# A change to a kernel

A Trainium2 kernel in raw Bass. Each change is traced through the code before it is run; then its result is given, and at the end why.

## The inputs

From the reference program:

~~~python
kernel_name = 'mk_conv_attn_hybrid_d2_conv_nchw1024_r4_29b6e8'
~~~

The reference program's inputs, by name, type and shape:

~~~text
x: float32 [16, 256, 14, 14]
L0_conv_w1: float32 [64, 256, 1, 1]
L0_conv_b1: float32 [64]
L0_conv_g1: float32 [64]
L0_conv_be1: float32 [64]
L0_conv_w2: float32 [64, 64, 3, 3]
L0_conv_b2: float32 [64]
L0_conv_g2: float32 [64]
L0_conv_be2: float32 [64]
L0_conv_w3: float32 [256, 64, 1, 1]
L0_conv_b3: float32 [256]
L0_conv_g3: float32 [256]
L0_conv_be3: float32 [256]
L0_conv_residual_scale: float32 [1]
L1_attn_w_qkv: float32 [256, 768]
L1_attn_w_out: float32 [256, 256]
L1_attn_b_out: float32 [256]
L1_ffn_gate_w: float32 [256, 8]
L1_ffn_gate_b: float32 [8]
L1_ffn_w1: float32 [8, 256, 1024]
L1_ffn_b1: float32 [8, 1024]
L1_ffn_w2: float32 [8, 1024, 256]
L1_ffn_b2: float32 [8, 256]
~~~

## The kernel

This version passes the check below. Parts that the changes do not touch are left out, as marked.

~~~python
from contextlib import ExitStack
import concourse.bass as bass
from concourse import mybir
F32 = mybir.dt.float32
I32 = mybir.dt.int32
FR = mybir.dt.float32r
U32 = mybir.dt.uint32
ALU = mybir.AluOpType
ACT = mybir.ActivationFunctionType
X = mybir.AxisListType.X
B, C, HW, SIDE = 16, 256, 196, 14
TOKENS = B * HW
MID = 64
HALF = HW // 2
TILES = B * 2
CHUNKS = 8
CW = 2 * HW
HEADS, DH = 16, 16
E, FF = 8, 1024
BN_EPS = LN_EPS = 1e-5
COLS = -(-TOKENS // 128)
NONE = E * COLS
ROW = C + E
SLOTS = (2 * TOKENS - E) // 128 + E
W1HI, W1LO, W2HI, W2LO = 0, 2 * FF, 4 * FF, 6 * FF
WSET = 8 * FF
BSET = FF + C
UNITS = 2 * E
UW = 2 * FF
EARLY = 4
LAG = {"in": 0, "norm": 1, "qkv": 2, "soft": 3, "ctx": 4, "out": 5, "norm2": 6}
STEPS = {
# ... lines 33 to 47 left out
ROUTE_LAG = 8
SLOTS_A = B + 9
HOT_LAG = 11
POOL_HALVES = 14
RING = 6
def after(stage, engine, name, i):
    steps = STEPS[stage][engine]
    return i * len(steps) + steps.index(name) + 1
def moe_block(nc, x, w1t, w2t, w3t, norms, res_scale, wqkv, wout, bout, gate_w, gate_b, ew1, ew2, eb, out):
    split_w = nc.dram_tensor("split_weights", [E, 128, 2, 2 * UW], F32, kind="Internal").ap()
    norm_rows = nc.dram_tensor("normalised_rows", [TOKENS + 128, ROW], F32, kind="Internal").ap()
    ctx = ExitStack()
    with ctx:
        def sb(name, shape, dt=F32):
            return ctx.enter_context(nc.sbuf_tensor(name, shape, dt))
        def sem(name):
            return ctx.enter_context(nc.semaphore(name))
# ... lines 65 to 122 left out
        meta = sb("meta", [128, 2])
        raw = [wset[:, a * 3 * UW:a * 3 * UW + UW].bitcast(F32) for a in range(2)]
        part_hi = [wset[:, a * 3 * UW + UW:a * 3 * UW + 2 * UW] for a in range(2)]
        part_lo = [wset[:, a * 3 * UW + 2 * UW:(a + 1) * 3 * UW] for a in range(2)]
        with ExitStack() as scope:
            def mem(name, shape, dt=F32):
                return scope.enter_context(nc.sbuf_tensor(name, shape, dt))
            pad = mem("pad", [128, B * 256], FR)
            mid2 = mem("mid2", [128, TOKENS], FR)
            relu = mem("relu", [128, 2, CW])
            w1s = mem("w1s", [128, 2, 128])
            w2s = mem("w2s", [128, 9, MID])
            w2h = mem("w2h", [128, 9, 2, MID], FR)
            w2l = mem("w2l", [128, 9, 2, MID], FR)
            w3s = mem("w3s", [128, C])
            w3h = mem("w3h", [128, C], FR)
            w3l = mem("w3l", [128, C], FR)
            padrow = scope.enter_context(nc.sbuf_tensor("padrow", [128, ROW], F32))
        with ExitStack() as scope:
            def mem(name, shape):
                return scope.enter_context(nc.sbuf_tensor(name, shape, F32))
            rows = mem("rows", [HALF, RING, 2, ROW])
            tc = mem("tc", [128, 2, 2, HW])
            xh = mem("xh", [HALF, 2, 2, C])
            qe = mem("qe", [HALF, 2, 2 * C])
            qn = mem("qn", [HALF, 2, 2 * C])
            ek = mem("ek", [128, 2, 2, HW])
            vT = mem("vT", [128, 3, 2, HW])
            ekt = mem("ekt", [HALF, 2, 2, C])
            cT = mem("cT", [128, 2, 2, 128])
            pr = mem("pr", [128, 2, 2, C])
            xT2 = mem("xT2", [128, 2, 2, HW])
        xrTh = sb("xrTh", [128, 2, C], FR)
        xrTl = sb("xrTl", [128, 2, C], FR)
        hb = sb("hb", [128, 2, FF])
        hTh = sb("hTh", [128, 2, FF], FR)
        hTl = sb("hTl", [128, 2, FF], FR)
        table_pad = sb("table_pad", [128, NONE + 1])
        yb = sb("yb", [128, 2, C])
        ys = sb("ys", [128, 2, C])
        ps = ctx.enter_context(nc.psum_tensor("ps", [128, 8, 512], F32))
        psT, psX, psQ, psK, psV = (ps[:, n, :] for n in range(5))
        psE, psC, psL = ps[:, 5, :], ps[:, 6, :], ps[:, 7, :]
        s_x = [sem(f"x_loaded{q}") for q in range(4)]
        s_w1 = sem("conv1_weights_loaded")
        s_wc = sem("conv_weights_loaded")
        s_wa = sem("attention_weights_loaded")
        s_const = sem("constants_built")
        s_conv = sem("conv_products")
        s_cst = sem("conv_stats")
        s_fin = sem("conv_coefficients")
        s_ca = sem("conv_applied")
        s_wh = sem("conv_weights_leading")
        s_wl = sem("conv_weights_rest")
        s_ph = sem("conv_input_leading")
        s_pl = sem("conv_input_rest")
        s_pp = sem("conv_input_rest_by_pool")
        s_sp = sem("softplus_steps")
        S = {st: {en: sem(f"{st}_steps_of_{en}") for en in STEPS[st]} for st in STEPS}
        s_rows = [sem(f"normalised_rows_written{a}") for a in range(RING // 2)]
        s_hrow = sem("one_hot_rows")
        s_hcol = sem("one_hot_columns")
        s_tmm = sem("table_products")
        s_tadd = sem("table_added")
        s_ids = sem("row_numbers_picked")
        s_kept = sem("row_numbers_kept")
        s_res = sem("residual_written")
        s_padw = sem("padding_written")
        s_cntp = sem("counts_summed")
        s_tab = sem("table_steps")
        s_raw = [sem(f"matrix_loaded{a}") for a in range(2)]
        s_hi = sem("leading_part_made")
        s_lo = sem("rest_made")
        s_split = [sem(f"matrix_split{a}") for a in range(2)]
        s_w = sem("expert_weights_loaded")
        s_xr = [sem(f"rows_loaded{p}") for p in range(2)]
        s_ws = sem("weight_picked")
        s_meta = sem("row_ends_kept")
        s_eT = sem("rows_turned")
        s_xhi = sem("turned_rows_leading")
        s_xlo = sem("turned_rows_rest")
        s_h = sem("hidden_products")
        s_hb = sem("hidden_biased")
        s_ge = sem("hidden_activated")
        s_hT = sem("hidden_turned")
        s_hhi = sem("turned_hidden_leading")
        s_hlo = sem("turned_hidden_rest")
        s_yp = sem("expert_products")
        s_y1 = sem("expert_biased")
        s_y = sem("expert_rows_ready")
        s_add = sem("rows_added")
        s_go = sem("adding_may_start")
        ps_chunk = lambda c, n=128: ps[0:n, c, 0:CW]
        block = ctx.enter_context(nc.Block())
        def wait_for(eng, stage, engine, name, i):
            if i >= 0:
                eng.wait_ge(S[stage][engine], after(stage, engine, name, i))
        def hot_rows(eng, q, between=None):
            g, k = q // 2, q % 2
            wait_for(eng, "route", "vec", "places", g)
            if q:
                eng.wait_ge(s_tmm, q)
            for t in range(4):
                eng.tensor_scalar(hot_row[:, t, :], iotf[0:HALF, 0:128], place[:, g % 2, 1, k, t:t + 1], None,
                                  ALU.is_equal).then_inc(s_hrow, 1)
                if between:
                    between()
        def hot_cols(eng, q, between=None):
            g, k = q // 2, q % 2
            wait_for(eng, "route", "vec", "places", g)
            if q:
                eng.wait_ge(s_tmm, q)
            for t in range(4):
                eng.tensor_scalar(hot_col[:, t, :], iotf[0:HALF, :], place[:, g % 2, 0, k, t:t + 1],
                                  tokid[:, 4 * g + t:4 * g + t + 1], ALU.is_equal, ALU.mult).then_inc(s_hcol, 1)
                if between:
                    between()
        @block.sync
        def _(sp):
            for q in range(4):
                for k in range(2):
                    sp.dma_start(img[:, 4 * q:4 * q + 4, k * HW:(k + 1) * HW],
                                 x[4 * q:4 * q + 4, k * 128:(k + 1) * 128, :].rearrange("b p n -> p b n")
                                 ).then_inc(s_x[q], 16)
                if q == 0:
                    for m in range(2):
                        sp.dma_start(w1s[:, :, m * MID:(m + 1) * MID],
                                     w1t.rearrange("(k p) m -> p k m", p=128)).then_inc(s_w1, 16)
            sp.dma_start(vecs[:, :, :, :], norms).then_inc(s_wc, 16)
            for h in range(2):
                part = slice(h * MID, (h + 1) * MID)
                sp.dma_start(w2s[part, :, :], w2t.rearrange("y x i o -> i (y x) o")).then_inc(s_wc, 16)
                sp.dma_start(w3s[part, :], w3t).then_inc(s_wc, 16)
            sp.dma_start(rs[:, 0:1], res_scale.rearrange("(a b) -> a b", a=1).to_broadcast([128, 1])).then_inc(s_wc, 16)
            def load_matrix(u):
                if u >= 2:
                    sp.wait_ge(s_lo, u - 1)
                src = ew1[u // 2] if u % 2 == 0 else ew2[u // 2]
                sp.dma_start(raw[u % 2].rearrange("p (k f) -> p k f", k=2 if u % 2 == 0 else 8),
                             src.rearrange("(k p) f -> p k f", p=128)).then_inc(s_raw[u % 2], 16)
            def store_parts(u):
                sp.wait_ge(s_hi, u + 1)
                sp.wait_ge(s_lo, u + 1)
                sp.dma_start(split_w[u // 2, :, u % 2, :],
                             wset[:, (u % 2) * 3 * UW + UW:(u % 2 + 1) * 3 * UW].bitcast(F32)).then_inc(s_split[u % 2], 16)
            load_matrix(0)
            load_matrix(1)
            sp.dma_start(wq[:, :, :], wqkv.rearrange("(k p) n -> p k n", p=128)).then_inc(s_wa, 16)
            sp.dma_start(wo[:, :, :], wout.rearrange("(k p) n -> p k n", p=128)).then_inc(s_wa, 16)
            sp.dma_start(gw[:, :, :], gate_w.rearrange("(k p) n -> p k n", p=128)).then_inc(s_wa, 16)
            for j in range(2):
                sp.dma_start(bo2[:, j, :], bout.rearrange("(a n) -> a n", a=1).to_broadcast([HALF, C])).then_inc(s_wa, 16)
            for j in range(4):
                sp.dma_start(gb[:, j, :], gate_b.rearrange("(a n) -> a n", a=1).to_broadcast([HALF, E])).then_inc(s_wa, 16)
            def load_part(e, n):
                p, w = e % 2, WSET // WPARTS
                if n or e:
                    sp.wait_ge(s_w, LOAD_E * e + 16 * n)
                if n < WPARTS:
                    sp.dma_start(wset[:, p * WSET + n * w:p * WSET + (n + 1) * w].bitcast(F32),
                                 split_w[e].rearrange("p m n -> p (m n)")[:, n * w:(n + 1) * w]).then_inc(s_w, 16)
                else:
                    sp.dma_start(bset[:, p * BSET:(p + 1) * BSET],
                                 eb[e:e + 1, :].to_broadcast([128, BSET])).then_inc(s_w, 16)
            def load_expert(e):
                for n in range(WPARTS + 1):
                    load_part(e, n)
            sp.wait_ge(s_const, NCONST)
            sp.dma_start(norm_rows[TOKENS:TOKENS + 128, :], padrow[:, :]).then_inc(s_padw, 16)
            sp.dma_start(out[TOKENS:TOKENS + 128, :], padrow[:, 0:C]).then_inc(s_padw, 16)
            def split_step(u):
                store_parts(u)
                if u + 2 < UNITS:
                    load_matrix(u + 2)
            for u in range(EARLY):
                split_step(u)
            for n in range(SLOTS_A):
                if n + EARLY < UNITS:
                    split_step(n + EARLY)
                i = n - LAG["out"]
                if 0 <= i < B:
                    wait_for(sp, "out", "vec", "add", i)
                    sp.dma_start(out[i * HW:(i + 1) * HW, :].rearrange("(j p) d -> p j d", p=HALF),
                                 img[0:HALF, i, 0:2 * C].rearrange("p (j d) -> p j d", j=2)).then_inc(s_res, 16)
                if n > ROUTE_LAG and n % 2:
                    g = (n - ROUTE_LAG) // 2
                    wait_for(sp, "route", "vec", "scale", g)
                    wait_for(sp, "norm2", "act", "norm1", 2 * g + 1)
                    at = (2 * g) % RING
                    sp.dma_start(norm_rows[2 * g * HW:(2 * g + 2) * HW, :].rearrange("(j p) d -> p j d", p=HALF),
                                 rows[:, at:at + 2, :, :].rearrange("p i j d -> p (i j) d")
                                 ).then_inc(s_rows[g % (RING // 2)], 16)
                if n == UNITS - EARLY:
                    for a in range(2):
                        sp.wait_ge(s_split[a], 16 * UNITS // 2)
                if UNITS - EARLY <= n <= UNITS - EARLY + WPARTS:
                    load_part(0, n - UNITS + EARLY)
            load_expert(1)
            sp.wait_ge(s_tab, TAB_STEPS)
            ends = [sp.value_load(last_tile[0:1, e - 2:e - 1], min_val=1, max_val=SLOTS) for e in range(2, E)]
            for e in range(2, E):
                sp.wait_ge(s_y1, ends[e - 2])
                load_expert(e)
        @block.gpsimd
        def _(pool):
            count = [0]
            def built(ins):
                ins.then_inc(s_const, 1)
                count[0] += 1
                pool.wait_ge(s_const, count[0])
# ... lines 333 to 336 left out
            built(pool.memset(lt[:, :, :], 1.0))
            built(pool.iota(tokid_i[:, :], pattern=[[HALF, TILES]], base=1, channel_multiplier=1))
            built(pool.iota(iot, pattern=[[1, NONE]], base=0, channel_multiplier=0))
            built(pool.affine_select(out=ident[:, :], in_=ident[:, :], compare_op=ALU.not_equal, fill=1.0,
                                     base=0, pattern=[[-1, 128]], channel_multiplier=1))
            built(pool.affine_select(out=upper[:, :], in_=upper[:, :], compare_op=ALU.is_gt, fill=0.0,
                                     base=0, pattern=[[1, HALF]], channel_multiplier=-1))
            hv = heads[:, :].rearrange("p (h d) -> p h d", d=DH)
            built(pool.affine_select(out=hv, in_=hv, compare_op=ALU.is_ge, fill=0.0,
                                     base=0, pattern=[[-DH, 8], [0, DH]], channel_multiplier=1))
            built(pool.affine_select(out=hv, in_=hv, compare_op=ALU.is_ge, fill=0.0,
                                     base=DH - 1, pattern=[[DH, 8], [0, DH]], channel_multiplier=-1))
            built(pool.affine_select(out=lt[:, :, :], in_=lt[:, :, :], compare_op=ALU.is_ge, fill=0.0,
                                     base=0, pattern=[[1, E], [-1, E]], channel_multiplier=0))
            built(pool.iota(cnti[:, :], pattern=[[0, E]], base=TOKENS + 1, channel_multiplier=1))
            built(pool.tensor_copy(spare[:, :], cnti[:, 0:1]))
            built(pool.tensor_copy(tokid[:, :], tokid_i[:, :]))
            built(pool.tensor_copy(iotf[:, :], iot))
            built(pool.memset(table[:, :], 0.0))
            for j in range(4):
                built(pool.tensor_copy(expert_id[:, j, :], iot[0:HALF, 0:E]))
            for j in range(4):
                built(pool.tensor_scalar(expert_row[:, j, :], expert_id[:, j, :], float(128 * COLS), None, ALU.mult))
            assert count[0] == NCONST
            def split_rest(u):
                a = u % 2
                pool.wait_ge(s_hi, u + 1)
                pool.tensor_tensor(part_lo[a], raw[a], part_hi[a].bitcast(F32), ALU.subtract).then_inc(s_lo, 1)
            pool.wait_ge(s_wh, 2)
            pool.tensor_tensor(w2l[:, :, :, :], w2s[:, :, :].unsqueeze(2).to_broadcast([128, 9, 2, MID]),
                               w2h[:, :, :, :].bitcast(F32), ALU.subtract).then_inc(s_wl, 1)
            pool.tensor_tensor(w3l[:, :], w3s[:, :], w3h[:, :].bitcast(F32), ALU.subtract).then_inc(s_wl, 1)
            for u in range(2):
                split_rest(u)
            pool.wait_ge(s_lo, 2)
            for c in range(1, CHUNKS, 2):
                pool.wait_ge(s_ph, CHUNKS + c + 1)
                pool.wait_ge(s_ca, CHUNKS + c + 1)
                at = mid2[MID:128, c * CW:(c + 1) * CW]
                pool.tensor_tensor(at, relu[MID:128, c % 2, :], at.bitcast(F32), ALU.subtract).then_inc(s_pp, 1)
            pool.wait_ge(s_pp, CHUNKS // 2)
            for u in range(2, EARLY):
                split_rest(u)
            def norm_bias(i):
                wait_for(pool, "norm", "act", "norm1", i)
                t = img[0:HALF, i, 0:2 * C]
                pool.tensor_tensor(t, t, bo2[:, :, :].rearrange("p j d -> p (j d)"), ALU.add).then_inc(S["norm"]["pool"], 1)
            def soft_q(i):
                p = i % 2
                wait_for(pool, "soft", "vec", "qrec", i)
                wait_for(pool, "ctx", "pe", "ctx", i - 2)
                pool.tensor_tensor(qn[:, p, :].rearrange("p (g d) -> p g d", d=DH),
                                   qe[:, p, :].rearrange("p (g d) -> p g d", d=DH),
                                   qr[:, p, 2, :].unsqueeze(2).to_broadcast([HALF, 2 * HEADS, DH]),
                                   ALU.mult).then_inc(S["soft"]["pool"], 1)
            pool.wait_ge(s_wa, 9 * 16)
            for n in range(SLOTS_A):
                if 0 <= n - HOT_LAG < POOL_HALVES:
                    hot_cols(pool, n - HOT_LAG)
                if 0 <= n - LAG["norm"] < B:
                    norm_bias(n - LAG["norm"])
                if 0 <= n - LAG["soft"] < B:
                    soft_q(n - LAG["soft"])
                if n + EARLY < UNITS:
                    split_rest(n + EARLY)
            pool.wait_ge(s_res, 16 * B)
            for a in range(RING // 2):
                pool.wait_ge(s_rows[a], 16 * len(range(a, B // 2, RING // 2)))
            pool.wait_ge(s_padw, 32)
            def gather(i, r):
                pool.wait_ge(s_ids, i + 1)
                if not isinstance(i, int) or i >= 2:
                    pool.wait_ge(s_meta, i - 1)
                    pool.wait_ge(s_eT, i - 1)
                    pool.sem_inc(s_go, 1)
                pool.indirect_dma_start(xr[:, r % 2, :], None, norm_rows,
                                        bass.IndirectOffsetOnAxis(ids[:, r % 4, :], 0)).then_inc(s_xr[r % 2], 16)
            def add_rows(i, r):
                pool.wait_ge(s_y, i + 1)
                pool.wait_ge(s_kept, i + 1)
                if not isinstance(i, int) or i >= 1:
                    pool.wait_ge(s_add, i * 16)
                pool.sem_inc(s_go, 1)
                pool.indirect_dma_start(out, bass.IndirectOffsetOnAxis(ids_add[:, r % 2, :], 0), ys[:, r % 2, :], None,
                                        compute_op=ALU.add).then_inc(s_add, 16)
            def pool_slot(m, r):
                if not isinstance(m, int) or m + 1 < SLOTS:
                    gather(m + 1, r + 1)
                if not isinstance(m, int) or 0 <= m - 2 < SLOTS:
                    add_rows(m - 2, r + 2)
            gather(0, 0)
            for m in range(4):
                pool_slot(m, m)
            with pool.Fori(0, SLOTS // 8 - 1) as g:
                for r in range(8):
                    pool_slot(8 * g + 4 + r, r)
            for m in range(SLOTS - 4, SLOTS + 2):
                pool_slot(m, m % 4)
            pool.wait_ge(s_add, 16 * SLOTS)
        @block.scalar
        def _(act):
            def split_leading(u):
                a = u % 2
                act.wait_ge(s_raw[a], 16 * (u // 2 + 1))
                if u >= 2:
                    act.wait_ge(s_split[a], 16 * (u // 2))
                act.copy(part_hi[a], raw[a]).then_inc(s_hi, 1)
            act.wait_ge(s_wc, 16 * NCW)
            act.copy(w2h[:, :, :, :], w2s[:, :, :].unsqueeze(2).to_broadcast([128, 9, 2, MID])).then_inc(s_wh, 1)
            act.copy(w3h[:, :], w3s[:, :]).then_inc(s_wh, 1)
            for u in range(2):
                split_leading(u)
            def apply(layer, c):
                if layer == 0 and c >= 2:
                    act.wait_ge(s_pl, c - 1)
                elif layer == 1 and c < 2:
                    act.wait_ge(s_pl, CHUNKS - 1 + c)
                elif layer == 1 and c % 2:
                    act.wait_ge(s_pp, c // 2)
                elif layer == 1:
                    act.wait_ge(s_pl, CHUNKS + c // 2)
                act.activation(relu[:, c % 2, :], ps_chunk(c), ACT.Relu, bias=coef[:, layer, 1, 0:1],
                               scale=coef[:, layer, 0, 0:1]).then_inc(s_ca, 1)
            act.wait_ge(s_fin, 1)
            for c in range(CHUNKS):
                apply(0, c)
            act.wait_ge(s_sp, 1)
            act.activation(rs[:, 2:3], rs[:, 1:2], ACT.Exp, scale=-1.0).then_inc(s_sp, 1)
# ... lines 465 to 476 left out
            def in_relu(i):
                p = i % 2
                for k in range(2):
                    wait_for(act, "in", "vec", f"mix{k}", i)
                    act.activation(tc[:, p, k, :], tc[:, p, k, :], ACT.Relu,
                                   bias=coef[:, 2, 1, k:k + 1]).then_inc(S["in"]["act"], 1)
            def in_keep(i):
                wait_for(act, "in", "pe", "turn", i)
                act.copy(img[0:HALF, i, 0:2 * C], psT[0:HALF, :]).then_inc(S["in"]["act"], 1)
            def normalise(stage, which, i, n, out):
                act.wait_ge(S["root"]["vec"], n * len(STEPS["root"]["vec"]))
                for j in range(2):
                    act.activation(out[j], img[0:HALF, i, j * C:(j + 1) * C], ACT.Identity,
                                   scale=sm[:, n % 2, 1, which, j:j + 1],
                                   bias=sm[:, n % 2, 3, which, j:j + 1]).then_inc(S[stage]["act"], 1)
            def norm_norm(i, n):
                wait_for(act, "norm", "pe", "xT", i - 2)
                normalise("norm", 0, i, n, [xh[:, i % 2, j, :] for j in range(2)])
            def norm2_norm(i, n):
                if i >= RING:
                    g = (i - RING) // 2
                    act.wait_ge(s_rows[g % (RING // 2)], 16 * (g // (RING // 2) + 1))
                normalise("norm2", 1, i, n, [rows[:, i % RING, j, 0:C] for j in range(2)])
            def norm_xT(i):
                wait_for(act, "norm", "pe", "xT", i)
                wait_for(act, "qkv", "pe", "k", i - 2)
                act.copy(xT[:, i % 2, :, :].rearrange("p k n -> p (k n)"), psX[:, 0:CW]).then_inc(S["norm"]["act"], 1)
            def soft_v(i):
                wait_for(act, "qkv", "pe", "v", i)
                wait_for(act, "out", "pe", "out", i - 3)
                act.copy(vT[:, i % 3, :, :].rearrange("p k n -> p (k n)"), psV[:, 0:CW]).then_inc(S["soft"]["act"], 1)
# ... lines 508 to 516 left out
            def soft_kT(i):
                p = i % 2
                wait_for(act, "soft", "pe", "kT", i)
                wait_for(act, "ctx", "pe", "ctx", i - 2)
                act.copy(ekt[:, p, :, :].rearrange("p j d -> p (j d)"), psE[0:HALF, :]).then_inc(S["soft"]["act"], 1)
            def ctx_proj(i):
                wait_for(act, "ctx", "pe", "proj", i)
                wait_for(act, "out", "pe", "out", i - 2)
                act.copy(pr[:, i % 2, :, :].rearrange("p k d -> p (k d)"), psE[:, :]).then_inc(S["ctx"]["act"], 1)
            def norm2_xT(i):
                wait_for(act, "norm2", "pe", "xT", i)
                wait_for(act, "norm2", "pe", "logits", i - 2)
                act.copy(xT2[:, i % 2, :, :].rearrange("p k n -> p (k n)"), psL[:, 0:CW]).then_inc(S["norm2"]["act"], 1)
            def route_exp(g):
                wait_for(act, "route", "vec", "sub", g)
                act.activation(rt[:, 0], rt[:, 0], ACT.Exp).then_inc(S["route"]["act"], 1)
            for n in range(SLOTS_A):
# ... lines 534 to 538 left out
                if n >= ROUTE_LAG and n % 2 == 0 and (n - ROUTE_LAG) // 2 < B // 2:
                    route_exp((n - ROUTE_LAG) // 2)
                if n + EARLY < UNITS:
                    split_leading(n + EARLY)
                for stage, do in (("norm", norm_xT), ("norm2", norm2_xT)):
                    if 0 <= n - LAG[stage] < B:
# ... lines 545 to 547 left out
            def pick_ids(i, r):
                column = act.value_load(tbi[0:1, 1, bass.ds(i, 1)], min_val=0, max_val=NONE)
                act.copy(ids[:, r % 4, :], table_ids[:, bass.ds(column, 1)]).then_inc(s_ids, 1)
            def keep_ids(i, r):
                act.wait_ge(s_ids, i + 1)
                if not isinstance(i, int) or i >= 2:
                    act.wait_ge(s_add, 16 * i - 16)
                act.copy(ids_add[:, r % 2, :], ids[:, r % 4, :]).then_inc(s_kept, 1)
            def turned(i, p):
                act.wait_ge(s_eT, i + 1)
                act.copy(xrTh[:, p, :], ps[:, 0, 0:C]).then_inc(s_xhi, 1)
            def gelu(i, p):
                for h in range(2):
                    act.wait_ge(s_hb, 2 * i + h + 1)
                    act.activation(hb[:, p, h * 512:(h + 1) * 512], hb[:, p, h * 512:(h + 1) * 512],
                                   ACT.Gelu).then_inc(s_ge, 1)
            def turned_hidden(i, p):
                for h in range(2):
                    act.wait_ge(s_hT, 2 * i + h + 1)
                    act.copy(hTh[:, p, h * 512:(h + 1) * 512], ps[:, 3 + h, :]).then_inc(s_hhi, 1)
# ... lines 568 to 591 left out
        def _(pe):
# ... lines 593 to 611 left out
            for c in range(CHUNKS):
                for h in range(2):
                    n = 2 * c + h
                    pe.wait_ge(s_ca, CHUNKS + n + 1 if n < 8 else 2 * CHUNKS + n - 7)
                    if c % 2:
                        pe.wait_ge(s_pp, c // 2 + 1)
                    else:
                        pe.wait_ge(s_pl, CHUNKS + c // 2 + 1)
                    for k, w in enumerate((w3h, w3l)):
# ... lines 621 to 683 left out
            def ctx_proj(i):
                p = i % 2
                wait_for(pe, "ctx", "vec", "ctx1", i)
                wait_for(pe, "soft", "act", "kT", min(i + 1, B - 1))
                for h in range(2):
                    last = pe.matmul(psE[:, h * C:(h + 1) * C], cT[:, p, h, :], wo[:, h, :], start=True, stop=True)
                last.then_inc(S["ctx"]["pe"], 1)
            def out_out(i):
                wait_for(pe, "ctx", "act", "proj", i)
                for j in range(2):
                    for h in range(2):
                        last = pe.matmul(psC[0:HALF, j * C:(j + 1) * C], vT[:, i % 3, h, j * HALF:(j + 1) * HALF],
                                         pr[:, i % 2, h, :], start=(h == 0), stop=(h == 1))
                last.then_inc(S["out"]["pe"], 1)
# ... lines 698 to 716 left out
            def route_rank(g):
                wait_for(pe, "route", "vec", "run3", g)
                wait_for(pe, "norm2", "act", "xT", min(2 * g + 3, B - 1))
                pe.matmul(psL[0:HALF, CW + 32:CW + 64], upper[:, :], rt[:, 4].rearrange("p t e -> p (t e)"),
                          start=True, stop=False)
                pe.matmul(psL[0:HALF, CW + 32:CW + 64], ones[:, 0:HALF],
                          run[:, g % 2, 0:4, :].rearrange("p t e -> p (t e)"),
                          start=False, stop=True).then_inc(S["route"]["pe"], 1)
# ... lines 725 to 749 left out
            def x_turn(i, p, late):
                pe.wait_ge(s_xr[p], (i // 2 + 1) * 16 if isinstance(i, int) else late)
                if not isinstance(i, int) or i >= 1:
                    pe.wait_ge(s_xlo, i)
                for k in range(2):
                    last = pe.transpose(ps[:, 0, k * 128:(k + 1) * 128], xr[:, p, k * 128:(k + 1) * 128], ident[:, :])
                last.then_inc(s_eT, 1)
            def products(dst, hi, lo, parts, column, to_rest, width):
                for k in range(parts):
                    for n, (rows_k, rest) in enumerate(((hi, 0), (hi, to_rest), (lo, 0))):
                        last = pe.matmul(dst, rows_k[:, k * 128:(k + 1) * 128], wset[:, bass.ds(column(k) + rest, width)],
                                         start=(k == 0 and n == 0), stop=(k == parts - 1 and n == 2))
                return last
            def expert_of(i):
                return pe.value_load(tbi[0:1, 0, bass.ds(i, 1)], min_val=0, max_val=E - 1)
            def experts_of(g):
                six = pe.value_load(packedi[0:1, bass.ds(g, 1)], min_val=0, max_val=8 ** 6 - 1)
                return [(six >> (3 * n)) & (E - 1) for n in range(6)]
            def hidden(i, p, e):
                off = (e & 1) * WSET
                pe.wait_ge(s_xlo, i + 1)
                for h in range(2):
                    if not isinstance(i, int) or i >= 1:
                        pe.wait_ge(s_hb, 2 * i - 1 + h)
                    products(ps[:, 1 + h, :], xrTh[:, p, :], xrTl[:, p, :], 2,
                             lambda k: off + W1HI + k * FF + h * 512, W1LO - W1HI, 512).then_inc(s_h, 1)
# ... lines 776 to 784 left out
            def expert_out(i, p, e):
                off = (e & 1) * WSET
                pe.wait_ge(s_hlo, 2 * i + 2)
                if not isinstance(i, int) or i >= 1:
                    pe.wait_ge(s_y1, i)
                products(ps[:, 5, 0:C], hTh[:, p, :], hTl[:, p, :], 8,
                         lambda k: off + W2HI + k * C, W2LO - W2HI, C).then_inc(s_yp, 1)
            pe.wait_ge(s_tab, TAB_STEPS)
            def pe_slot(m, p, before=None, e=None, late=None):
                st = isinstance(m, int)
                if before is None:
                    e = expert_of(m - 1) if 0 <= m - 1 < SLOTS else None
                    before = expert_of(m - 2) if m >= 2 else None
                if not st or 0 <= m - 2 < SLOTS:
                    h_turn(m - 2, p)
# ... lines 800 to 818 left out
        def _(dve):
            V, I = nc.vector, s_sp
            done = [0]
            def chain(ins):
                ins.then_inc(s_cst, 1)
                done[0] += 1
                dve.wait_ge(s_cst, done[0])
            def stat(ins):
                ins.then_inc(s_cst, 1)
                done[0] += 1
            def coefficients(m, parts, halves, mult=None):
                P, H = slice(0, parts), slice(0, halves)
# ... lines 831 to 839 left out
                for n in range(3):
                    chain(V.tensor_tensor(t, y, y, ALU.mult))
                    chain(V.scalar_tensor_tensor(out=t, in0=t, scalar=-0.5, in1=v, op0=ALU.mult, op1=ALU.mult))
                    chain(V.scalar_tensor_tensor(out=y, in0=t, scalar=1.5, in1=y, op0=ALU.add, op1=ALU.mult))
                V.tensor_tensor(d, vecs[P, m, 0, H], d, ALU.subtract)
                chain(V.tensor_tensor(coef[P, m, 0, H], y, vecs[P, m, 1, H], ALU.mult))
                chain(V.tensor_tensor(d, d, coef[P, m, 0, H], ALU.mult))
# ... lines 847 to 858 left out
            for c in range(CHUNKS):
# ... lines 860 to 864 left out
                V.tensor_tensor(inside[MID:128], src[MID:128], inside[MID:128].bitcast(F32),
                                ALU.subtract).then_inc(s_pl, 1)
            V.scalar_tensor_tensor(out=rs[:, 1:2], in0=rs[:, 0:1], scalar=-1.0, in1=rs[:, 0:1], op0=ALU.mult,
                                   op1=ALU.max).then_inc(s_sp, 1)
# ... lines 869 to 875 left out
            for c in range(CHUNKS):
                dve.wait_ge(s_ca, CHUNKS + c + 1)
                V.tensor_copy(mid2[:, c * CW:(c + 1) * CW], relu[:, c % 2, :]).then_inc(s_ph, 1)
                if c % 2 == 0:
                    dve.wait_ge(s_ph, CHUNKS + c + 1)
                    at = mid2[MID:128, c * CW:(c + 1) * CW]
                    V.tensor_tensor(at, relu[MID:128, c % 2, :], at.bitcast(F32), ALU.subtract).then_inc(s_pl, 1)
            for c in range(CHUNKS):
                for h in range(2):
# ... lines 885 to 894 left out
            def fill():
                for one in chains:
                    next(one, None)
            def in_mix(i):
                p = i % 2
                wait_for(dve, "in", "pe", "turn", i - 2)
                for k in range(2):
                    V.scalar_tensor_tensor(out=tc[:, p, k, :], in0=img[:, i, (2 + k) * HW:(3 + k) * HW],
                                           scalar=coef[:, 2, 0, k:k + 1], in1=img[:, i, k * HW:(k + 1) * HW],
                                           op0=ALU.mult, op1=ALU.add).then_inc(S["in"]["vec"], 1)
                    fill()
# ... lines 906 to 916 left out
                def root(ins):
                    ins.then_inc(S["root"]["vec"], 1)
                    r[0] += 1
# ... lines 920 to 923 left out
                    wait_for(dve, "norm2", "act", "norm1", n - 2 - LAG["norm2"])
                root(V.tensor_scalar(v, mv[:, W, q, :, 1], LN_EPS, None, ALU.add))
                yield
                dve.wait_ge(S["root"]["vec"], r[0])
                root(V.tensor_scalar(y.bitcast(I32), v.bitcast(I32), 1, -1, ALU.logical_shift_right, ALU.bitwise_xor))
                yield
                dve.wait_ge(S["root"]["vec"], r[0])
                root(V.tensor_scalar(y.bitcast(I32), y.bitcast(I32), MAGIC, None, ALU.add))
                for _ in range(3):
                    yield
                    dve.wait_ge(S["root"]["vec"], r[0])
                    root(V.tensor_tensor(t, y, y, ALU.mult))
                    yield
                    dve.wait_ge(S["root"]["vec"], r[0])
                    root(V.scalar_tensor_tensor(out=t, in0=t, scalar=-0.5, in1=v, op0=ALU.mult, op1=ALU.mult))
                    yield
                    dve.wait_ge(S["root"]["vec"], r[0])
                    root(V.scalar_tensor_tensor(out=y, in0=t, scalar=1.5, in1=y, op0=ALU.add, op1=ALU.mult))
                yield
                dve.wait_ge(S["root"]["vec"], r[0])
                root(V.scalar_tensor_tensor(out=m, in0=mv[:, W, q, :, 0], scalar=-1.0, in1=y,
                                            op0=ALU.mult, op1=ALU.mult))
            def soft_maxes(i):
                p = i % 2
                wait_for(dve, "qkv", "pe", "k", i)
                V.tensor_reduce(kx[:, p, 0, :], psK[:, 0:CW].rearrange("p (h n) -> p h n", h=2), X,
                                ALU.max).then_inc(S["soft"]["vec"], 1)
                fill()
                wait_for(dve, "soft", "vec", "kmax", i)
                V.tensor_scalar(kx[:, p, 1, :], kx[:, p, 0, :], -1.0, None, ALU.mult).then_inc(S["soft"]["vec"], 1)
                fill()
                q = psQ[0:HALF, :].rearrange("p (g d) -> p g d", d=DH)
                V.tensor_reduce(qr[:, p, 0, :], q, X, ALU.max).then_inc(S["soft"]["vec"], 1)
                fill()
                wait_for(dve, "soft", "vec", "qmax", i)
                wait_for(dve, "soft", "pool", "q", i - 2)
                V.tensor_tensor(qe[:, p, :].rearrange("p (g d) -> p g d", d=DH), q,
                                qr[:, p, 0, :].unsqueeze(2).to_broadcast([HALF, 2 * HEADS, DH]),
                                ALU.subtract).then_inc(S["soft"]["vec"], 1)
                fill()
            def soft_sums(i):
                p = i % 2
                wait_for(dve, "soft", "act", "qexp", i)
                V.tensor_reduce(qr[:, p, 1, :], qe[:, p, :].rearrange("p (g d) -> p g d", d=DH), X,
                                ALU.add).then_inc(S["soft"]["vec"], 1)
                fill()
                wait_for(dve, "soft", "vec", "qsum", i)
                V.reciprocal(qr[:, p, 2, :], qr[:, p, 1, :]).then_inc(S["soft"]["vec"], 1)
                fill()
                V.reciprocal(kx[:, p, 3, :], kx[:, p, 2, :]).then_inc(S["soft"]["vec"], 1)
            def ctx_ctx(i):
                p = i % 2
                wait_for(dve, "soft", "vec", "krec", i)
                wait_for(dve, "ctx", "pe", "ctx", i)
                for h in range(2):
                    V.scalar_tensor_tensor(out=cT[:, p, h, :], in0=psC[:, h * 128:(h + 1) * 128],
                                           scalar=kx[:, p, 3, h:h + 1], in1=heads[:, :],
                                           op0=ALU.mult, op1=ALU.mult).then_inc(S["ctx"]["vec"], 1)
            def out_add(i):
                wait_for(dve, "out", "pe", "out", i)
                wait_for(dve, "norm", "pool", "bias", i)
                V.tensor_tensor(img[0:HALF, i, 0:2 * C], psC[0:HALF, :], img[0:HALF, i, 0:2 * C],
                                ALU.add).then_inc(S["out"]["vec"], 1)
            r = [0]
            def over(v, k=E):
                return v.unsqueeze(2).to_broadcast([HALF, 4, k])
            L, one1, one2, both, comb, pos = (rt[:, n] for n in (0, 2, 3, 4, 5, 6))
            def step(name, g, reads=None):
                if reads is not None:
                    wait_for(dve, "route", "vec", reads, g)
                assert after("route", "vec", name, g) == done_r[0] + 1
                done_r[0] += 1
                return S["route"]["vec"], 1
            done_r = [0]
            def route_choose(g):
                v = rv[:, g % 2]
                wait_for(dve, "norm2", "pe", "logits", 2 * g + 1)
                sig = step("bias", g)
                V.tensor_tensor(L, psL[0:HALF, CW:CW + 32].rearrange("p (t e) -> p t e", e=E), gb[:, :, :],
                                ALU.add).then_inc(*sig)
                yield
                sig = step("max", g, "bias")
                V.tensor_reduce(v[:, 0, :], L, X, ALU.max).then_inc(*sig)
                yield
                sig = step("sub", g, "max")
                V.tensor_tensor(L, L, over(v[:, 0, :]), ALU.subtract).then_inc(*sig)
            def route_top(g):
                v = rv[:, g % 2]
                wait_for(dve, "route", "act", "exp", g)
                sig = step("sum", g)
                V.tensor_reduce(v[:, 1, :], L, X, ALU.add).then_inc(*sig)
                yield
                sig = step("rec", g, "sum")
                V.reciprocal(v[:, 2, :], v[:, 1, :]).then_inc(*sig)
                yield
                sig = step("prob", g, "rec")
                V.tensor_tensor(L, L, over(v[:, 2, :]), ALU.mult).then_inc(*sig)
                yield
                for t in range(4):
                    sig = step(f"top{t}", g, "prob" if t == 0 else None)
                    V.max(top[:, t, :], L[:, t, :]).then_inc(*sig)
                yield
                for t in range(4):
                    sig = step(f"at{t}", g, "top3" if t == 0 else None)
                    V.max_index(topi[:, t, :], top[:, t, :], L[:, t, :]).then_inc(*sig)
                sig = step("den", g)
                V.scalar_tensor_tensor(out=v[:, 3, :], in0=top[:, :, 0], scalar=1e-9, in1=top[:, :, 1],
                                       op0=ALU.add, op1=ALU.add).then_inc(*sig)
                yield
                sig = step("atf", g, "at3")
                V.tensor_copy(topf[:, :, :], topi[:, :, 0:2]).then_inc(*sig)
                sig = step("denr", g, "den")
                V.reciprocal(v[:, 4, :], v[:, 3, :]).then_inc(*sig)
                yield
                sig = step("one1", g, "atf")
                V.tensor_tensor(one1, expert_id[:, :, :], over(topf[:, :, 0]), ALU.is_equal).then_inc(*sig)
                sig = step("one2", g)
                V.tensor_tensor(one2, expert_id[:, :, :], over(topf[:, :, 1]), ALU.is_equal).then_inc(*sig)
                yield
                wait_for(dve, "route", "pe", "rank", g - 1)
                sig = step("both", g, "one2")
                V.tensor_tensor(both, one1, one2, ALU.add).then_inc(*sig)
                yield
                def run_step(t, reads):
                    sig = step(f"run{t}", g, reads)
                    dst = run[:, g % 2, t + 1, :] if t < 3 else run[:, (g + 1) % 2, 0, :]
                    V.tensor_tensor(dst, run[:, g % 2, t, :], both[:, t, :], ALU.add).then_inc(*sig)
                run_step(0, "both")
# ... lines 1052 to 1062 left out
            def route_slots(g):
                v = rv[:, g % 2]
                wait_for(dve, "route", "pe", "rank", g)
                wait_for(dve, "norm2", "pe", "logits", min(2 * g + 3, B - 1))
                sig = step("pos", g)
                V.tensor_tensor(pos, psL[0:HALF, CW + 32:CW + 64].rearrange("p (t e) -> p t e", e=E),
                                expert_row[:, :, :], ALU.add).then_inc(*sig)
                yield
                for k, one in enumerate((one1, one2)):
                    sig = step(f"pos{k + 1}", g, "pos")
                    V.tensor_tensor(rt[:, 7 + k], pos, one, ALU.mult).then_inc(*sig)
                yield
                for k in range(2):
                    sig = step(f"slot{k + 1}", g, f"pos{k + 1}")
                    V.tensor_reduce(v[:, 5 + k, :], rt[:, 7 + k], X, ALU.add).then_inc(*sig)
                yield
                sig = step("slots", g, "slot2")
                V.tensor_copy(slot[:, 0], v[:, 5:7, :]).then_inc(*sig)
                yield
                sig = step("column", g, "slots")
                V.tensor_scalar(slot[:, 1], slot[:, 0], 7, None, ALU.logical_shift_right).then_inc(*sig)
                sig = step("row", g)
                V.tensor_scalar(slot[:, 2], slot[:, 0], 127, None, ALU.bitwise_and).then_inc(*sig)
                yield
                if g >= 2:
                    dve.wait_ge(s_tmm, 2 * (g - 1))
                sig = step("places", g, "row")
                V.tensor_copy(place[:, g % 2], slot[:, 1:3]).then_inc(*sig)
            def add_table(q):
                dve.wait_ge(s_tmm, q + 1)
                if q:
                    dve.wait_ge(s_tadd, q)
                V.tensor_tensor(table[:, 0:NONE], psT[:, 0:NONE], table[:, 0:NONE], ALU.add).then_inc(s_tadd, 1)
            tab = [0]
            def link(ins):
                ins.then_inc(s_tab, 1)
                tab[0] += 1
            def tile_table():
# ... lines 1101 to 1131 left out
                dve.wait_ge(s_tab, tab[0])
                link(V.tensor_tensor(tb[:, 3, :], iotf[:, 0:64], tb[:, 2, :], ALU.subtract))
                yield
                dve.wait_ge(s_tab, tab[0])
                link(V.scalar_tensor_tensor(out=tb[:, 3, :], in0=tb[:, 1, :], scalar=float(COLS), in1=tb[:, 3, :],
                                            op0=ALU.mult, op1=ALU.add))
                yield
                dve.wait_ge(s_tab, tab[0])
                link(V.tensor_scalar(tbi[:, 1, :], tb[:, 3, :], float(NONE), None, ALU.min))
                yield
                dve.wait_ge(s_tab, tab[0])
                link(V.tensor_scalar(tb[:, 4, :], tb[:, 1, :], float(E - 1), None, ALU.min))
                yield
                dve.wait_ge(s_tab, tab[0])
                link(V.tensor_copy(tbi[:, 0, :], tb[:, 4, :]))
                yield
                dve.wait_ge(s_tab, tab[0])
                link(V.tensor_copy(tb[:, 0, 2:SLOTS + 2], tb[:, 4, 0:SLOTS]))
                yield
                dve.wait_ge(s_tab, tab[0])
                t5 = tb[:, 0, 0:SLOTS + 4].rearrange("p (g t) -> p g t", t=4)
                N4 = SLOTS // 4
                link(V.tensor_copy(packed[:, 0, 1:N4], t5[:, 1:N4, 0]))
                yield
                dve.wait_ge(s_tab, tab[0])
                for n in range(1, 6):
                    src = t5[:, 1:N4, n] if n < 4 else t5[:, 2:N4 + 1, n - 4]
                    link(V.scalar_tensor_tensor(out=packed[:, n % 2, 1:N4], in0=src, scalar=float(8 ** n),
                                                in1=packed[:, (n + 1) % 2, 1:N4], op0=ALU.mult, op1=ALU.add))
                    yield
                    dve.wait_ge(s_tab, tab[0])
                link(V.tensor_copy(packedi[:, 1:N4], packed[:, 1, 1:N4]))
                yield
                dve.wait_ge(s_tab, tab[0])
                link(V.tensor_tensor(is_expert, tb[:, 4, :].unsqueeze(2).to_broadcast([128, 64, E]),
                                     iotf[:, 0:E].unsqueeze(1).to_broadcast([128, 64, E]), ALU.is_equal))
                yield
                dve.wait_ge(s_tab, tab[0])
            for n in range(SLOTS_A):
                i = {stage: n - LAG[stage] for stage in LAG}
                on = {stage: 0 <= i[stage] < B for stage in LAG}
                g = (n - ROUTE_LAG) // 2
                pair = 0 <= g < B // 2
                if n % 2 == 1 and pair:
                    chains[1] = route_top(g)
                if on["norm"]:
                    wait_for(dve, "in", "act", "keep", i["norm"])
                    stats("norm", 0, i["norm"], n)
                if on["norm2"]:
                    wait_for(dve, "out", "vec", "add", i["norm2"])
                    stats("norm2", 1, i["norm2"], n)
                if on["norm"] or on["norm2"]:
                    chains[0] = inverse_roots(n, 0 if on["norm"] else 1, 2 if on["norm2"] else 1)
                    fill()
                if on["soft"]:
                    soft_maxes(i["soft"])
                if n > HOT_LAG:
                    add_table(n - HOT_LAG - 1)
                    fill()
                if on["out"]:
                    out_add(i["out"])
                    fill()
                if on["in"]:
                    in_mix(i["in"])
                if n % 2 == 0 and g >= 1:
                    chains[1] = route_slots(g - 1)
                for _ in chains[0]:
                    next(chains[1], None)
                if on["ctx"]:
                    ctx_ctx(i["ctx"])
                    fill()
                if n % 2 == 0 and pair:
                    for _ in chains[1]:
                        pass
                    chains[1] = route_choose(g)
                    fill()
                if on["soft"]:
                    soft_sums(i["soft"])
                if n == SLOTS_A - 1:
                    chains[0] = tile_table()
                for _ in chains[1]:
                    next(chains[0], None)
                if 0 <= n - HOT_LAG < B:
                    hot_rows(dve, n - HOT_LAG, fill)
                    if n - HOT_LAG >= POOL_HALVES:
                        hot_cols(dve, n - HOT_LAG, fill)
            for q in range(SLOTS_A - HOT_LAG - 1, B):
                if q > SLOTS_A - HOT_LAG - 1:
                    hot_rows(dve, q, fill)
                    hot_cols(dve, q, fill)
                add_table(q)
            for _ in chains[0]:
                pass
            dve.wait_ge(s_tadd, B)
            link(V.tensor_scalar(table_pad[:, :], table[:, :], 0.0, spare[:, 0:1], ALU.is_equal, ALU.mult))
            dve.wait_ge(s_tab, tab[0])
            link(V.scalar_tensor_tensor(out=table_ids[:, :], in0=table_pad[:, :], scalar=-1.0, in1=table[:, :],
                                        op0=ALU.add, op1=ALU.add))
            assert tab[0] == TAB_STEPS, tab[0]
            def turned_hidden(i, p):
                for h in range(2):
                    dve.wait_ge(s_hhi, 2 * i + h + 1)
                    part = slice(h * 512, (h + 1) * 512)
                    V.tensor_tensor(hTl[:, p, part], ps[:, 3 + h, :], hTh[:, p, part].bitcast(F32),
                                    ALU.subtract).then_inc(s_hlo, 1)
            def turned(i, p, e):
                dve.wait_ge(s_w, e * LOAD_E + LOAD_E)
                dve.wait_ge(s_xhi, i + 1)
                V.tensor_tensor(xrTl[:, p, :], ps[:, 0, 0:C], xrTh[:, p, :].bitcast(F32), ALU.subtract).then_inc(s_xlo, 1)
            def expert_of(i):
                return dve.value_load(tbi[0:1, 0, bass.ds(i, 1)], min_val=0, max_val=E - 1)
            def experts_of(g):
                six = dve.value_load(packedi[0:1, bass.ds(g, 1)], min_val=0, max_val=8 ** 6 - 1)
                return [(six >> (3 * n)) & (E - 1) for n in range(6)]
            def bias_hidden(i, p, e):
                off = (e & 1) * BSET
                for h in range(2):
                    dve.wait_ge(s_h, 2 * i + h + 1)
                    V.tensor_tensor(hb[:, p, h * 512:(h + 1) * 512], ps[:, 1 + h, :],
                                    bset[:, bass.ds(off + h * 512, 512)], ALU.add).then_inc(s_hb, 1)
            def finish(i, p, e):
                off = (e & 1) * BSET
                dve.wait_ge(s_yp, i + 1)
                V.tensor_tensor(yb[:, p, :], ps[:, 5, 0:C], bset[:, bass.ds(off + FF, C)], ALU.add).then_inc(s_y1, 1)
                if not isinstance(i, int) or i >= 2:
                    dve.wait_ge(s_add, i * 16 - 16)
                dve.wait_ge(s_y1, i + 1)
                dve.wait_ge(s_meta, i + 1)
                V.tensor_scalar(ys[:, p, :], yb[:, p, :], meta[:, p:p + 1], None, ALU.mult).then_inc(s_y, 1)
            def keep_row_ends(i, p, late):
                dve.wait_ge(s_xr[p], (i // 2 + 1) * 16 if isinstance(i, int) else late)
                if not isinstance(i, int) or i >= 2:
                    dve.wait_ge(s_y, i - 1)
# ... lines 1265 to 1270 left out
            def vec_slot(m, p, before=None, e=None, now=None, late=None):
                st = isinstance(m, int)
                if before is None:
                    e = expert_of(m - 1) if 0 <= m - 1 < SLOTS else None
                    before = expert_of(m - 2) if m >= 2 else None
                    now = expert_of(m) if m < SLOTS else None
                if not st or 0 <= m - 2 < SLOTS:
                    turned_hidden(m - 2, p)
# ... lines 1279 to 1299 left out
NCONST = 28
WPARTS = 4
LOAD_E = 16 * (WPARTS + 1)
NCW = 6
MAGIC = 0x5F3759DF + 1
TAB_STEPS = 26
_NAMES = ["x", "w1t", "w2t", "w3t", "norms", "res_scale", "wqkv", "wout", "bout", "gate_w", "gate_b", "ew1", "ew2", "eb"]
def kernel(x, L0_conv_w1, L0_conv_b1, L0_conv_g1, L0_conv_be1, L0_conv_w2, L0_conv_b2, L0_conv_g2, L0_conv_be2,
# ... lines 1308 to 1331 left out
    for name, value in zip(_NAMES, values):
        a = np.ascontiguousarray(value)
        arrays[f"in_{name}"] = a
        args.append(nc.dram_tensor(f"in_{name}", a.shape, mybir.dt.from_np(a.dtype), kind="ExternalInput").ap())
    args.append(nc.dram_tensor("out_0", (TOKENS + 128, C), F32, kind="ExternalOutput").ap())
# ... lines 1337 to 1341 left out
~~~

## The check

Each version is built for the chip and then run in the instruction-level simulator with its race detector on. The run must end, and the outputs must be finite and agree with the reference within bounds. A version can fail by a data race, a semaphore race, a deadlock, NaN or inf, wrong values, a read of memory that it has not written, or a refusal by the build. The simulator fills memory that was never written with NaN and refuses most reads of bytes that still belong to an earlier tile. The race detector takes semaphore waits and drains, with what follows from them, as order. Queue order serves between TensorE's matmuls and transposes, except in the row-tile case below; on another engine it does not order a compute instruction's write after an earlier compute instruction's read, whatever the distance. It also counts as data races, when nothing orders them, two engines on one PSUM bank and 32-partition quadrant, reads included; two matmuls from different row tiles of one tiling mode into one bank and quadrant; and two Pool instructions in which different Q7 cores both read or both write the same 16 partitions, the cores being counted from each operand's start partition. A wait on an engine's compute instruction covers its earlier compute instructions. Most reads of SBUF or PSUM bytes last written under another tensor's name are refused, padding included.

## Change 1, to the kernel above

~~~diff
--- before.py
+++ after.py
@@ -192,7 +192,8 @@
         s_tab = sem("table_steps")
         s_raw = [sem(f"matrix_loaded{a}") for a in range(2)]
         s_hi = sem("leading_part_made")
-        s_lo = sem("rest_made")
+        s_lo = sem("early_rest_made")
+        s_lo_vec = sem("late_rest_made")
         s_split = [sem(f"matrix_split{a}") for a in range(2)]
         s_w = sem("expert_weights_loaded")
         s_xr = [sem(f"rows_loaded{p}") for p in range(2)]
@@ -254,15 +255,20 @@
                 sp.dma_start(w2s[part, :, :], w2t.rearrange("y x i o -> i (y x) o")).then_inc(s_wc, 16)
                 sp.dma_start(w3s[part, :], w3t).then_inc(s_wc, 16)
             sp.dma_start(rs[:, 0:1], res_scale.rearrange("(a b) -> a b", a=1).to_broadcast([128, 1])).then_inc(s_wc, 16)
+            def rest_made(u):
+                if u < EARLY:
+                    sp.wait_ge(s_lo, u + 1)
+                else:
+                    sp.wait_ge(s_lo_vec, u - EARLY + 1)
             def load_matrix(u):
                 if u >= 2:
-                    sp.wait_ge(s_lo, u - 1)
+                    rest_made(u - 2)
                 src = ew1[u // 2] if u % 2 == 0 else ew2[u // 2]
                 sp.dma_start(raw[u % 2].rearrange("p (k f) -> p k f", k=2 if u % 2 == 0 else 8),
                              src.rearrange("(k p) f -> p k f", p=128)).then_inc(s_raw[u % 2], 16)
             def store_parts(u):
                 sp.wait_ge(s_hi, u + 1)
-                sp.wait_ge(s_lo, u + 1)
+                rest_made(u)
                 sp.dma_start(split_w[u // 2, :, u % 2, :],
                              wset[:, (u % 2) * 3 * UW + UW:(u % 2 + 1) * 3 * UW].bitcast(F32)).then_inc(s_split[u % 2], 16)
             load_matrix(0)
@@ -397,8 +403,6 @@
                     norm_bias(n - LAG["norm"])
                 if 0 <= n - LAG["soft"] < B:
                     soft_q(n - LAG["soft"])
-                if n + EARLY < UNITS:
-                    split_rest(n + EARLY)
             pool.wait_ge(s_res, 16 * B)
             for a in range(RING // 2):
                 pool.wait_ge(s_rows[a], 16 * len(range(a, B // 2, RING // 2)))
@@ -984,6 +988,10 @@
                 wait_for(dve, "norm", "pool", "bias", i)
                 V.tensor_tensor(img[0:HALF, i, 0:2 * C], psC[0:HALF, :], img[0:HALF, i, 0:2 * C],
                                 ALU.add).then_inc(S["out"]["vec"], 1)
+            def split_rest(u):
+                a = u % 2
+                dve.wait_ge(s_hi, u + 1)
+                V.tensor_tensor(part_lo[a], raw[a], part_hi[a].bitcast(F32), ALU.subtract).then_inc(s_lo_vec, 1)
             r = [0]
             def over(v, k=E):
                 return v.unsqueeze(2).to_broadcast([HALF, 4, k])
@@ -1193,6 +1201,8 @@
                     fill()
                 if on["in"]:
                     in_mix(i["in"])
+                if EARLY <= n - 1 + EARLY < UNITS:
+                    split_rest(n - 1 + EARLY)
                 if n % 2 == 0 and g >= 1:
                     chains[1] = route_slots(g - 1)
                 for _ in chains[0]:
~~~

### Trace

1. The diff, hunk by hunk.
 - Semaphores: `s_lo` gets a new label, and `s_lo_vec` is added.
 - Sync engine: `rest_made(u)` waits `s_lo >= u + 1` for `u < 4`, else `s_lo_vec >= u - 3`. `load_matrix` and `store_parts` now call it.
 - Pool slot loop: `split_rest(n + EARLY)` is removed (u = 4..15).
 - Vector: a `split_rest(u)` is defined that waits on `s_hi`, reads `raw[a]` and `part_hi[a]`, writes `part_lo[a]`, and increments `s_lo_vec`.
 - Vector slot loop: `split_rest(n - 1 + EARLY)` is placed between `in_mix` and `route_slots`.

2. Semaphore counts. Pool still runs `split_rest` for u = 0, 1 and then 2, 3, so `s_lo` ends at 4. The largest wait is `rest_made(3)`, which needs 4. Pool's own `pool.wait_ge(s_lo, 2)` is unchanged. On Vector, the guard `EARLY <= n - 1 + EARLY < UNITS` with UNITS = 16 holds for n = 1..12, so u = 4..15 and there are 12 increments. `rest_made(15)` waits for 12. The counts match, and each semaphore has one incrementing engine, so no different increment can satisfy a wait. One more semaphore is a small addition against the 256 on the core, of which some are reserved.

3. Operand legality. `part_lo[a]` is a float32r slice of `wset`, and the two inputs are float32 views of the same SBUF tensor, all 128 partitions from partition 0, 2048 columns. Vector already writes float32r from a float32 subtract in `V.tensor_tensor(at, relu[...], at.bitcast(F32), ALU.subtract)`. The VectorE page warns about two SBUF inputs that start in different quadrants. Here both start in quadrant 0, so that hang condition does not arise. No PSUM is touched.

4. Is `raw[a]` fully loaded before Vector reads it? Take u = 4, at slot n = 1. Vector waits `s_hi >= 5`. The fifth `s_hi` increment is Scalar's `split_leading(4)`, which waited `s_raw[0] >= 48`, that is loads 0, 2 and 4. The load therefore reaches Vector through Scalar, and `part_hi[0]` is written by that same copy. For u = 9 the wait is `s_hi >= 10` behind `s_raw[1] >= 80`; for u = 15, `s_hi >= 16` behind `s_raw[1] >= 128`. Each closes.

5. Does Vector overwrite `part_lo[a]` while an earlier store still reads it? For u = 4 the earlier reader is the store of unit 2. `split_leading(4)` waits `s_split[0] >= 32`, the stores of 0 and 2, before it increments `s_hi`. That also orders Pool's old write of `part_lo[0]` for unit 2, since that store waited `s_lo >= 3`. For u = 15 the wait is `s_split[1] >= 112`, the stores of units 1 to 13. The handover from Pool to Vector is ordered.

6. Is `raw[a]` reloaded too soon? `load_matrix(6)` runs after `store_parts(4)` and waits `s_lo_vec >= 1`, which is unit 4's subtract. Vector had waited for Scalar's copy of unit 4, so both readers are done. `load_matrix(15)` needs `rest_made(13)`, `s_lo_vec >= 10`. No overlap remains.

7. Is `wset` reused for expert weights before Vector is done? At n = 12 the sync engine waits both `s_split[a]` for 128. Store 15 was issued only after `s_lo_vec >= 12`. `load_part(0, 0)` then writes `wset[0:2048]`, the bytes of `raw[0]`, whose last readers handled unit 14. The later parts and `load_expert(1)` follow the same waits. Closed.

8. Is there a wait cycle? Sync slot n now waits for Vector slot n + 1.
 - Slot 0: `store_parts(4)` needs Vector's `split_rest(4)` in slot 1, which needs Scalar's `split_leading(4)` in slot 0. Units 4 and 5 were loaded in the early loop.
 - Scalar slot 2, `split_leading(6)`, needs load 6 and store 4 from sync slot 0, hence the middle of Vector slot 1.
 - In general Scalar slot n needs the middle of Vector slot n - 1, whose new wait is on Scalar slot n - 2. The chain goes strictly backwards.

9. Could the placement within a Vector slot close a loop through `normalise`? Scalar slot n waits for `root` of slot n, and Vector drains `chains[0]` after `split_rest(n + 3)`. That subtract needs `s_hi >= n + 4`, made by Scalar in slot n - 1. The one-slot delay matters here: it keeps Vector from waiting on a Scalar copy of its own slot. The inside of Scalar's slot is partly left out, but the printed waits in `route_exp`, `in_relu` and `in_keep` look to the same slot or earlier ones.

10. The sync engine also feeds Scalar back through `s_rows`. At slot 12, `norm2_norm(6)` waits for rows group 0, stored in sync slot 9. That slot first runs `split_step(13)`, needing the middle of Vector slot 10, and then waits for `scale` of group 0, due from Vector slot 9's `route_top` (its end is left out). At slot 14, group 1 comes from sync slot 11, which needs `split_rest(15)` in Vector slot 12. Both sources precede the waiting slot. Residual stores wait `out_add` of the same slot number, also earlier than the new wait.

11. Neighbours on Vector. `split_rest` stands after `in_mix`, which writes `tc`, and before the chains, which wait on their own semaphores. The `route` assertion uses `done_r`, the `tab` count uses `s_tab`, and neither sees `s_lo_vec`. The new write goes only to `wset`. Nothing around it reads or writes the same bytes.

12. Waits that leave with Pool's block. Pool loses late waits on `s_hi`. Its remaining accesses carry their own: `norm_bias` on `norm1`, `soft_q` on `qrec` and `ctx`, `hot_cols` on `places` and `s_tmm`. In the slot loop Sync no longer learns of Pool's progress through `s_lo`, but its `out` store waits `add`, and `out_add` waits Pool's `bias`. The gather phase still waits `s_res`, `s_rows` and `s_padw`.

13. Weighing. No fault is met on any printed path. The riskiest new access is Vector's write of `part_lo[a]` over bytes an outgoing store reads; it is closed by `act.wait_ge(s_split[a], 16 * (u // 2))` ahead of the `s_hi` increment that Vector awaits. The possible cycle is closed by the index `n - 1 + EARLY`. The values are the same float32 subtraction. The forecast is that the version passes, with a small remainder for left-out lines.

Verdict before the run: it passes the check (chance of passing: 91 in 100).

### Result

The version passed the check. It also gave the right result on a Trainium2 chip.

## Why change 1 passed

A near version failed with a semaphore race:

~~~text
SemaphoreRace: DVE (I-7486) increments semaphore 158:rest_made from 4 to 5 and is not ordered after SP (I-99)'s wait for it >= 4, which can be met by Pool (I-440) (incremented it to 4) and also by this update: on hardware the wait may pass after either.
~~~

From that version to this one:

~~~diff
--- before.py
+++ after.py
@@ -193,5 +193,6 @@
         s_raw = [sem(f"matrix_loaded{a}") for a in range(2)]
         s_hi = sem("leading_part_made")
-        s_lo = sem("rest_made")
+        s_lo = sem("early_rest_made")
+        s_lo_vec = sem("late_rest_made")
         s_split = [sem(f"matrix_split{a}") for a in range(2)]
         s_w = sem("expert_weights_loaded")
@@ -255,7 +256,12 @@
                 sp.dma_start(w3s[part, :], w3t).then_inc(s_wc, 16)
             sp.dma_start(rs[:, 0:1], res_scale.rearrange("(a b) -> a b", a=1).to_broadcast([128, 1])).then_inc(s_wc, 16)
+            def rest_made(u):
+                if u < EARLY:
+                    sp.wait_ge(s_lo, u + 1)
+                else:
+                    sp.wait_ge(s_lo_vec, u - EARLY + 1)
             def load_matrix(u):
                 if u >= 2:
-                    sp.wait_ge(s_lo, u - 1)
+                    rest_made(u - 2)
                 src = ew1[u // 2] if u % 2 == 0 else ew2[u // 2]
                 sp.dma_start(raw[u % 2].rearrange("p (k f) -> p k f", k=2 if u % 2 == 0 else 8),
@@ -263,5 +269,5 @@
             def store_parts(u):
                 sp.wait_ge(s_hi, u + 1)
-                sp.wait_ge(s_lo, u + 1)
+                rest_made(u)
                 sp.dma_start(split_w[u // 2, :, u % 2, :],
                              wset[:, (u % 2) * 3 * UW + UW:(u % 2 + 1) * 3 * UW].bitcast(F32)).then_inc(s_split[u % 2], 16)
@@ -986,5 +992,5 @@
                 a = u % 2
                 dve.wait_ge(s_hi, u + 1)
-                V.tensor_tensor(part_lo[a], raw[a], part_hi[a].bitcast(F32), ALU.subtract).then_inc(s_lo, 1)
+                V.tensor_tensor(part_lo[a], raw[a], part_hi[a].bitcast(F32), ALU.subtract).then_inc(s_lo_vec, 1)
             r = [0]
             def over(v, k=E):
~~~

The easiest place to break was the handover of counting from Pool to Vector. Pool still splits units 0 to 3; Vector splits units 4 to 15. In the near version both incremented one `s_lo`.

Sync's wait for 4 comes from `store_parts(3)` or `load_matrix(5)`; I-99 is likely the first. Vector's unit 4 needs only `s_hi >= 5`. Behind that, `split_leading(4)` needs load 4 and stores 0 and 2, all issued before that wait. So Vector's increment is not ordered after the wait, as the message says ("from 4 to 5"). Vector could also have supplied the fourth count while Pool's unit 3 was unfinished, and `store_parts(3)` would have stored an unready rest (not run).

The rule comes from the message: a wait must not be one that another engine's unordered increment can also meet. Here `.then_inc(s_lo_vec, 1)` and `rest_made(u)` separate the counts. `s_lo` ends at 4, from Pool only; `s_lo_vec` ends at 12, from Vector only. In the kernel before the change Pool made every increment in order, so a count of 4 or more implied unit 3.

The trace in hindsight. The forecast was right. Step 2 decided it: "each semaphore has one incrementing engine", with ends 4 and 12, is what the near version lacked. It did not work out that a shared count leaves Vector's unit 4 unordered with sync's wait for 4. The recounts agree: 80 for unit 9 and 112 for unit 15 in steps 4 and 5, 10 for load 15 in step 6, 128 in step 7. Steps 9 and 10 rested partly on left-out lines (Scalar's slot body, the end of `route_top`). The pass settles their doubt about a wait cycle in the simulator, and the chip run gave the right result.

To carry over. When part of a loop's work moves to another engine, check whether both engines now increment one semaphore, and whether the new engine's first increment is ordered after each wait meant for the old engine's last one, or after the increments that this wait counts.
